# Moving the opening's second round of query/key turns into the slot schedule of the first group

A Trainium2 kernel in raw Bass, reviewed for correctness before it was run.

## The reference

~~~python
import numpy as np
import jax
import jax.numpy as jnp
def _softmax(x, axis=-1):
    return jax.nn.softmax(x, axis=axis)
def _gelu(x):
    return jax.nn.gelu(x, approximate=True)
def _silu(x):
    return jax.nn.silu(x)
def _sigmoid(x):
    return jax.nn.sigmoid(x)
def _layernorm(x, axis=-1, eps=1e-05):
    m = jnp.mean(x, axis=axis, keepdims=True)
    v = jnp.var(x, axis=axis, keepdims=True)
    return (x - m) / jnp.sqrt(v + eps)
def _scatter_add(tgt, idx, src, axis=0):
    return tgt.at[idx].add(src)
def _segment_sum(src, seg, n):
    return jax.ops.segment_sum(src, seg, n)
kernel_name = 'mk_xattn_ffn_d1_seqx_r4_aa7a8a'
def setup_inputs(seed: int=0):
    np.random.seed(seed)
    _w = jnp.asarray
    def _rec_inputs():
        import jax
        import jax.numpy as jnp
        _rk = jax.random.key(seed)
        x = -4.161e-06 + 1 * jax.random.normal(jax.random.fold_in(_rk, 1), (4, 512, 512), jnp.float32)
        _lenS = 512 - jax.random.randint(jax.random.fold_in(_rk, 7), (4,), 0, max(1, 512 // 4) + 1, jnp.int32)
        _lenS2 = 512 - jax.random.randint(jax.random.fold_in(_rk, 8), (4,), 0, max(1, 512 // 4) + 1, jnp.int32)
        _ctx_2048P = jax.random.normal(jax.random.fold_in(_rk, 11), (4, 16, 512), jnp.float32)
        _ctx_2048c = jax.random.dirichlet(jax.random.fold_in(_rk, 511), 0.3 * jnp.ones((16,), jnp.float32), (4, 512))
        _ctx_2048t = jnp.einsum('bsk,bkd->bsd', _ctx_2048c, _ctx_2048P)
        _ctx_2048t = _ctx_2048t * jax.lax.rsqrt(jnp.mean(jnp.square(_ctx_2048t)) + 1e-12) * 0.953939
        ctx_2048 = -0.000192764 + 0.999654 * (_ctx_2048t + 0.3 * jax.random.normal(jax.random.fold_in(_rk, 611), (4, 512, 512), jnp.float32))
        return (x, ctx_2048)
    x, ctx_2048 = _rec_inputs()
    def _L0_xattn_setup():
        import jax, jax.numpy as jnp
        import numpy as np
        FP8_MAX = 448.0
        EPS = 1e-05
        def _fp8_roundtrip(x):
            return x.astype(jnp.float8_e4m3fn).astype(jnp.float32)
        def _div_clamp_fp8(x, scale):
            y = jnp.clip(x.astype(jnp.float32) / scale, -FP8_MAX, FP8_MAX)
            y = y.astype(jnp.bfloat16).astype(jnp.float32)
            return _fp8_roundtrip(y)
        def _ln(x, w, b):
            mu = jnp.mean(x, axis=-1, keepdims=True)
            var = jnp.mean(jnp.square(x - mu), axis=-1, keepdims=True)
            return (x - mu) * jax.lax.rsqrt(var + EPS) * w + b
        def _fp8_linear_pertensor(x, wq, w_scale, in_scale):
            xq = _div_clamp_fp8(x, in_scale)
            return jnp.einsum('bsi,oi->bso', xq * in_scale, wq) * w_scale
        def _gqa(q, k, v):
            scale = 1.0 / np.sqrt(q.shape[-1])
            scores = jnp.einsum('bsghd,btgd->bghst', q, k) * scale
            p = jax.nn.softmax(scores, axis=-1)
            return jnp.einsum('bghst,btgd->bsghd', p, v)
        key = jax.random.key(seed)
        ks = jax.random.split(key, 8)
        B, S, SC, H, NH, G, D = (2, 512, 128, 512, 16, 8, 128)
        def qw(k, out_f, in_f):
            w = jax.random.normal(k, (out_f, in_f), jnp.float32) * 0.02
            sc = jnp.max(jnp.abs(w)) / FP8_MAX
            return (_fp8_roundtrip(w / sc), sc.astype(jnp.float32))
        wq, wq_s = qw(ks[0], NH * D, H)
        wqx, wqx_s = qw(ks[1], NH * D, H)
        wk, wk_s = qw(ks[2], G * D, H)
        wv, wv_s = qw(ks[3], G * D, H)
        wproj, wp_s = qw(ks[4], H, 2 * NH * D)
        return {'hidden_states': jax.random.normal(ks[5], (B, S, H), jnp.float32), 'cond': jax.random.normal(ks[6], (B, SC, H), jnp.float32), 'ln_w': jnp.ones((H,), jnp.float32), 'ln_b': jnp.zeros((H,), jnp.float32), 'wq': wq, 'wq_scale': wq_s, 'q_in_scale': jnp.full((H,), 0.05, jnp.float32), 'wqx': wqx, 'wqx_scale': wqx_s, 'qx_in_scale': jnp.full((H,), 0.05, jnp.float32), 'wk': wk, 'wk_scale': wk_s, 'k_in_scale': jnp.full((H,), 0.05, jnp.float32), 'wv': wv, 'wv_scale': wv_s, 'v_in_scale': jnp.full((H,), 0.05, jnp.float32), 'w_kv_x': jax.random.normal(ks[7], (2 * G * D, H), jnp.float32) * 0.02, 'qln_w': jnp.ones((D,), jnp.float32), 'qln_b': jnp.zeros((D,), jnp.float32), 'kln_w': jnp.ones((D,), jnp.float32), 'kln_b': jnp.zeros((D,), jnp.float32), 'qxln_w': jnp.ones((D,), jnp.float32), 'qxln_b': jnp.zeros((D,), jnp.float32), 'kxln_w': jnp.ones((D,), jnp.float32), 'kxln_b': jnp.zeros((D,), jnp.float32), 'wproj': wproj, 'proj_w_scale': wp_s, 'proj_in_scale': jnp.asarray(0.05, jnp.float32), 'proj_smooth': jnp.full((2 * NH * D,), 0.05, jnp.float32)}
    _L0_xattn_all = _L0_xattn_setup()
    _L0_xattn_in = {k: v for k, v in _L0_xattn_all.items() if k in ('ln_w', 'ln_b', 'wq', 'wq_scale', 'q_in_scale', 'wqx', 'wqx_scale', 'qx_in_scale', 'wk', 'wk_scale', 'k_in_scale', 'wv', 'wv_scale', 'v_in_scale', 'w_kv_x', 'qln_w', 'qln_b', 'kln_w', 'kln_b', 'qxln_w', 'qxln_b', 'kxln_w', 'kxln_b', 'wproj', 'proj_w_scale', 'proj_in_scale', 'proj_smooth')}
    del _L0_xattn_all
    def _L0_ffn_setup():
        import jax, jax.numpy as jnp
        import numpy as np
        DIM = 512
        HID = 1408
        ZERO_POINT = 128.0
        def _qlinear(x, wq, scale):
            W = (wq.astype(jnp.float32) - ZERO_POINT) * scale[:, None]
            return jnp.einsum('bsd,hd->bsh', x, W)
        key = jax.random.key(seed)
        ks = jax.random.split(key, 7)
        B, S = (4, 512)
        sg = jax.random.uniform(ks[1], (HID,)) * (0.02 / np.sqrt(DIM)) + 0.0001
        su = jax.random.uniform(ks[3], (HID,)) * (0.02 / np.sqrt(DIM)) + 0.0001
        sd = jax.random.uniform(ks[5], (DIM,)) * (0.02 / np.sqrt(HID)) + 0.0001
        return {'x': jax.random.normal(ks[0], (B, S, DIM), dtype=jnp.float32), 'wq_gate': jax.random.randint(ks[2], (HID, DIM), 0, 64, dtype=jnp.int32), 's_gate': sg, 'wq_up': jax.random.randint(ks[4], (HID, DIM), 0, 64, dtype=jnp.int32), 's_up': su, 'wq_down': jax.random.randint(ks[6], (DIM, HID), 0, 64, dtype=jnp.int32), 's_down': sd}
    _L0_ffn_all = _L0_ffn_setup()
    _L0_ffn_in = {k: v for k, v in _L0_ffn_all.items() if k in ('wq_gate', 's_gate', 'wq_up', 's_up', 'wq_down', 's_down')}
    del _L0_ffn_all
    return {'x': x, 'ctx_2048': ctx_2048, 'L0_xattn_ln_w': _L0_xattn_in['ln_w'], 'L0_xattn_ln_b': _L0_xattn_in['ln_b'], 'L0_xattn_wq': _L0_xattn_in['wq'], 'L0_xattn_wq_scale': _L0_xattn_in['wq_scale'], 'L0_xattn_q_in_scale': _L0_xattn_in['q_in_scale'], 'L0_xattn_wqx': _L0_xattn_in['wqx'], 'L0_xattn_wqx_scale': _L0_xattn_in['wqx_scale'], 'L0_xattn_qx_in_scale': _L0_xattn_in['qx_in_scale'], 'L0_xattn_wk': _L0_xattn_in['wk'], 'L0_xattn_wk_scale': _L0_xattn_in['wk_scale'], 'L0_xattn_k_in_scale': _L0_xattn_in['k_in_scale'], 'L0_xattn_wv': _L0_xattn_in['wv'], 'L0_xattn_wv_scale': _L0_xattn_in['wv_scale'], 'L0_xattn_v_in_scale': _L0_xattn_in['v_in_scale'], 'L0_xattn_w_kv_x': _L0_xattn_in['w_kv_x'], 'L0_xattn_qln_w': _L0_xattn_in['qln_w'], 'L0_xattn_qln_b': _L0_xattn_in['qln_b'], 'L0_xattn_kln_w': _L0_xattn_in['kln_w'], 'L0_xattn_kln_b': _L0_xattn_in['kln_b'], 'L0_xattn_qxln_w': _L0_xattn_in['qxln_w'], 'L0_xattn_qxln_b': _L0_xattn_in['qxln_b'], 'L0_xattn_kxln_w': _L0_xattn_in['kxln_w'], 'L0_xattn_kxln_b': _L0_xattn_in['kxln_b'], 'L0_xattn_wproj': _L0_xattn_in['wproj'], 'L0_xattn_proj_w_scale': _L0_xattn_in['proj_w_scale'], 'L0_xattn_proj_in_scale': _L0_xattn_in['proj_in_scale'], 'L0_xattn_proj_smooth': _L0_xattn_in['proj_smooth'], 'L0_ffn_wq_gate': _L0_ffn_in['wq_gate'], 'L0_ffn_s_gate': _L0_ffn_in['s_gate'], 'L0_ffn_wq_up': _L0_ffn_in['wq_up'], 'L0_ffn_s_up': _L0_ffn_in['s_up'], 'L0_ffn_wq_down': _L0_ffn_in['wq_down'], 'L0_ffn_s_down': _L0_ffn_in['s_down']}
def reference(x, ctx_2048, L0_xattn_ln_w, L0_xattn_ln_b, L0_xattn_wq, L0_xattn_wq_scale, L0_xattn_q_in_scale, L0_xattn_wqx, L0_xattn_wqx_scale, L0_xattn_qx_in_scale, L0_xattn_wk, L0_xattn_wk_scale, L0_xattn_k_in_scale, L0_xattn_wv, L0_xattn_wv_scale, L0_xattn_v_in_scale, L0_xattn_w_kv_x, L0_xattn_qln_w, L0_xattn_qln_b, L0_xattn_kln_w, L0_xattn_kln_b, L0_xattn_qxln_w, L0_xattn_qxln_b, L0_xattn_kxln_w, L0_xattn_kxln_b, L0_xattn_wproj, L0_xattn_proj_w_scale, L0_xattn_proj_in_scale, L0_xattn_proj_smooth, L0_ffn_wq_gate, L0_ffn_s_gate, L0_ffn_wq_up, L0_ffn_s_up, L0_ffn_wq_down, L0_ffn_s_down):
    import jax
    import jax.numpy as jnp
    def _L0_xattn_ref(hidden_states, cond, ln_w, ln_b, wq, wq_scale, q_in_scale, wqx, wqx_scale, qx_in_scale, wk, wk_scale, k_in_scale, wv, wv_scale, v_in_scale, w_kv_x, qln_w, qln_b, kln_w, kln_b, qxln_w, qxln_b, kxln_w, kxln_b, wproj, proj_w_scale, proj_in_scale, proj_smooth):
        import jax, jax.numpy as jnp
        import numpy as np
        FP8_MAX = 448.0
        EPS = 1e-05
        def _fp8_roundtrip(x):
            return x.astype(jnp.float8_e4m3fn).astype(jnp.float32)
        def _div_clamp_fp8(x, scale):
            y = jnp.clip(x.astype(jnp.float32) / scale, -FP8_MAX, FP8_MAX)
            y = y.astype(jnp.bfloat16).astype(jnp.float32)
            return _fp8_roundtrip(y)
        def _ln(x, w, b):
            mu = jnp.mean(x, axis=-1, keepdims=True)
            var = jnp.mean(jnp.square(x - mu), axis=-1, keepdims=True)
            return (x - mu) * jax.lax.rsqrt(var + EPS) * w + b
        def _fp8_linear_pertensor(x, wq, w_scale, in_scale):
            xq = _div_clamp_fp8(x, in_scale)
            return jnp.einsum('bsi,oi->bso', xq * in_scale, wq) * w_scale
        def _gqa(q, k, v):
            scale = 1.0 / np.sqrt(q.shape[-1])
            scores = jnp.einsum('bsghd,btgd->bghst', q, k) * scale
            p = jax.nn.softmax(scores, axis=-1)
            return jnp.einsum('bghst,btgd->bsghd', p, v)
        b, s, _ = hidden_states.shape
        sc = cond.shape[1]
        d = qln_w.shape[0]
        nh = wq.shape[0] // d
        g = wk.shape[0] // d
        hpg = nh // g
        ln_out = _ln(hidden_states, ln_w, ln_b)
        q = _fp8_linear_pertensor(ln_out, wq, wq_scale, q_in_scale).reshape(b, s, g, hpg, d)
        q = _ln(q, qln_w, qln_b)
        k = _fp8_linear_pertensor(ln_out, wk, wk_scale, k_in_scale).reshape(b, s, g, d)
        k = _ln(k, kln_w, kln_b)
        v = _fp8_linear_pertensor(ln_out, wv, wv_scale, v_in_scale).reshape(b, s, g, d)
        core = _gqa(q, k, v).reshape(b, s, nh * d)
        qx = _fp8_linear_pertensor(ln_out, wqx, wqx_scale, qx_in_scale).reshape(b, s, g, hpg, d)
        qx = _ln(qx, qxln_w, qxln_b)
        kvx = jnp.einsum('bsi,oi->bso', cond, w_kv_x)
        kx, vx = jnp.split(kvx, 2, axis=-1)
        kx = _ln(kx.reshape(b, sc, g, d), kxln_w, kxln_b)
        vx = vx.reshape(b, sc, g, d)
        xout = _gqa(qx, kx, vx).reshape(b, s, nh * d)
        cat = jnp.concatenate([core, xout], axis=-1)
        catq = _div_clamp_fp8(cat, proj_smooth)
        return jnp.einsum('bsi,oi->bso', catq, wproj) * (proj_in_scale * proj_w_scale)
    def _L0_ffn_ref(x, wq_gate, s_gate, wq_up, s_up, wq_down, s_down):
        import jax, jax.numpy as jnp
        import numpy as np
        DIM = 512
        HID = 1408
        ZERO_POINT = 128.0
        def _qlinear(x, wq, scale):
            W = (wq.astype(jnp.float32) - ZERO_POINT) * scale[:, None]
            return jnp.einsum('bsd,hd->bsh', x, W)
        gate = _qlinear(x, wq_gate, s_gate)
        gate = jax.nn.silu(gate)
        up = _qlinear(x, wq_up, s_up)
        return _qlinear(gate * up, wq_down, s_down)
    x = x + _L0_xattn_ref(_layernorm(x, axis=-1), ctx_2048, L0_xattn_ln_w, L0_xattn_ln_b, L0_xattn_wq, L0_xattn_wq_scale, L0_xattn_q_in_scale, L0_xattn_wqx, L0_xattn_wqx_scale, L0_xattn_qx_in_scale, L0_xattn_wk, L0_xattn_wk_scale, L0_xattn_k_in_scale, L0_xattn_wv, L0_xattn_wv_scale, L0_xattn_v_in_scale, L0_xattn_w_kv_x, L0_xattn_qln_w, L0_xattn_qln_b, L0_xattn_kln_w, L0_xattn_kln_b, L0_xattn_qxln_w, L0_xattn_qxln_b, L0_xattn_kxln_w, L0_xattn_kxln_b, L0_xattn_wproj, L0_xattn_proj_w_scale, L0_xattn_proj_in_scale, L0_xattn_proj_smooth)
    x = x + _L0_ffn_ref(_layernorm(x, axis=-1), L0_ffn_wq_gate, L0_ffn_s_gate, L0_ffn_wq_up, L0_ffn_s_up, L0_ffn_wq_down, L0_ffn_s_down)
    return x
_drawn_inputs = setup_inputs
def setup_inputs(seed=0):
    import zlib
    import numpy as np
    out = dict(_drawn_inputs(seed))
    spreads = {'L0_xattn_ln_w': (1.0, 0.6),
     'L0_xattn_ln_b': (0.0, 0.1),
     'L0_xattn_q_in_scale': (0.05000000074505806, 0.6),
     'L0_xattn_qx_in_scale': (0.05000000074505806, 0.6),
     'L0_xattn_k_in_scale': (0.05000000074505806, 0.6),
     'L0_xattn_v_in_scale': (0.05000000074505806, 0.6),
     'L0_xattn_qln_w': (1.0, 0.6),
     'L0_xattn_qln_b': (0.0, 0.8),
     'L0_xattn_kln_w': (1.0, 0.6),
     'L0_xattn_kln_b': (0.0, 0.8),
     'L0_xattn_qxln_w': (1.0, 0.6),
     'L0_xattn_qxln_b': (0.0, 0.692),
     'L0_xattn_kxln_w': (1.0, 0.6),
     'L0_xattn_kxln_b': (0.0, 0.8),
     'L0_xattn_proj_smooth': (0.05000000074505806, 0.2)}
    factors = {'L0_ffn_s_up': 2.936, 'L0_ffn_s_down': 3.076}
    for name, (base, spread) in spreads.items():
        noise = np.random.default_rng([zlib.crc32(name.encode()), seed]).standard_normal(out[name].shape)
        drawn = base * np.exp(spread * noise) if base else spread * noise
        out[name] = jnp.asarray(drawn.astype(out[name].dtype))
    for name, factor in factors.items():
        out[name] = (out[name] * factor).astype(out[name].dtype)
    return out
~~~

## The kernel before

This version passed the check below.

Parts that the change does not touch are left out, as marked.

~~~python
import itertools
from contextlib import ExitStack
import numpy as np
import concourse.bass as bass
from concourse import mybir
F32 = mybir.dt.float32
BF16 = mybir.dt.bfloat16
I16 = mybir.dt.int16
I32 = mybir.dt.int32
ALU = mybir.AluOpType
ACT = mybir.ActivationFunctionType
AX_X = mybir.AxisListType.X
P = 128
B, T, DM = 4, 512, 512
NTOK = B * T
G, D = 8, 128
HPG = 2
NH = G * HPG
CH = DM // P
TT = T // P
HID = 1408
HC = HID // P
SETS = 4
GW = 8 * D
WP_HALF = 2 * NH // 2
HEADS = 2 * HPG
UNITS = HEADS * TT
TILES = 2 * TT
EPS = 1e-5
FP8_MAX = 448.0
ZERO_POINT = 128.0
EXPONENT = 0x7F80
MIN_BINADE = 2.0 ** -6
KEEP4 = 24.0
MAX_BINADE = 256.0
PP_BUFS = 4
PT_BUFS = 4
FREE = 1
W_FREE = 2
QUANT_STEPS = 4
WP_CASTS, FFN_CASTS = 4, 5
COLS = {}
# ... lines 43 to 46 left out
NCOLS = sum(n for _, n in COLS.values())
def block_kernel(nc, x, ctx_t, w_group, w_proj, w_ffn, cols, s_down, out):
# ... lines 49 to 52 left out
    heads_dram = nc.dram_tensor("quantised_heads", (B, G, P, HEADS * T), BF16, kind="Internal").ap()
    packed = nc.dram_tensor("packed_weights", (P, (G * HEADS + HC) * DM + CH * 2 * HID), BF16, kind="Internal").ap()
    smooth_dram = nc.dram_tensor("inverse_smooth", (G, HEADS * D), F32, kind="Internal").ap()
    stack = ExitStack()
    with stack:
        def sb(name, shape, dt):
            return stack.enter_context(nc.sbuf_tensor(name, shape, dt))
        def psum(name):
            return stack.enter_context(nc.psum_tensor(name, [P, 512], F32))
        def sem(name):
            return stack.enter_context(nc.semaphore(name))
# ... lines 64 to 110 left out
        RB = (SETS + 2) * CH * T
        PART, PAR = CH * GW, 2 * CH * GW
# ... lines 113 to 118 left out
        W_FIRST = B * RB
# ... lines 120 to 159 left out
        pt = carve([PT_BUFS, 2 * TT, P], BF16)
        qn = carve([TILES, 3 * D], F32)
        heads_n = carve([2, T], BF16)
        heads_t = carve([HEADS, T], BF16)
# ... lines 164 to 180 left out
        IN_BANKS = [*ps_o, ps_y]
        ps_up = ps_o
        EARLY_BANKS = [*ps_pj, ps_qt]
        OUT_BANKS = [*EARLY_BANKS, ps_s[1]]
        START_BANKS = [*ps_pj, *ps_s]
# ... lines 186 to 270 left out
        LN_STEPS = 2 * TT
        ACT_FIRST = 2
        CTX_DIRECT = 2
        LATE_FROM = 2
        LATE_SLOTS = (7, 10, 13, 15, 17, 20, 23, 25, 27, 30)
        CTX_SLOTS = (2, 3, 4, 5, 7, 12, 22, 30)
# ... lines 277 to 279 left out
        GU_AT = G * HEADS * DM
        WD_AT = GU_AT + CH * 2 * HID
        WP_PIECES = G * HEADS // 2
        WD_PIECES = -(-HC // 2)
        WP_CUT = GU_AT // WP_CASTS
        FFN_CUT = -(-(CH * 2 * HID + HC * DM) // FFN_CASTS)
        SLOTS = B * UNITS
        GROUP_TILES = B * TILES
        GROUP_HEADS = B * HEADS
        MAX_LAG, EXP_LAG, LO_LAG, TURN_LAG = 1, 1, 1, 3
        PV_LAG, Y_LAG, HEAD_LAG, STORE_LAG = 5, 6, 10, 12
        SQ_LAG, VAR_LAG, QN_LAG = 1, 1, 2
        QT_SLOTS = (10, 12, 14)
        QK_LAG, FULL_LAG, REST_LAG = 0, 1, 3
        QUANT_LAG, QUANT_END_LAG = 6, 9
        SCALE_CUTS = (0, 1, 4, 5, 7)
        FIRST_PREP = {"sums": (6, 16, 26, 37), "scale0": (8, 18, 28, 38), "scale1": (9, 19, 29, 39),
                      "scale2": (10, 20, 31, 41), "scale3": (11, 21, 32, 42), "hi0": (12, 22, 33, 43),
                      "hi1": (13, 23, 34, 44), "lo": (14, 24, 36, 46)}
        PREP = {"sums": 3, "scale0": 6, "scale1": 7, "scale2": 10, "scale3": 11, "hi0": 14, "hi1": 14, "lo": 15}
        PREP_BASE = (-20, -4, 12, 28)
        EARLY_LOADS, HALF_STEP = 2, 2
        LOAD_BASE = (-32, -16, 0, 16)
        FIRST_LOADS = {CH + 2: 19, CH + 3: 30, 2 * CH: 42, 2 * CH + 1: 52}
        SMOOTH_SLOT = 36
        UNIT_FREE = PV_LAG
        TAIL = 4 + STORE_LAG
        HEADS_FIRST, HEADS_PIECES = SLOTS - UNITS + 3, 2 * G
        CLIP_FIRST = HEADS_FIRST + 1
        OUT_FIRST = HEADS_FIRST + 2
        NEXT_HEADS, NEXT_CLIP = SLOTS + 3, SLOTS + 7
        SUM_SLOTS = (SLOTS + 6, SLOTS + 6, SLOTS + 8)
        NEXT_CUTS = (0, 22, 26, G * HEADS)
        EARLY_TILES, OUT_PAIR, DRAIN_STEP, THIRD_LAG = 3, HEADS // 2, 16, 4
        X_FIRST, X_DONE = WP_PIECES, WP_PIECES + TT
        GU_DONE = X_DONE + CH * 2 * HID // GW
        LAST_AT = SLOTS * (G - 1)
        TAIL_AT = [LAST_AT - SLOTS + 52 + 2 * n for n in range(WP_PIECES // 2)]
        TAIL_AT += [LAST_AT + 4 + 19 * n // 10 for n in range(GU_DONE - WP_PIECES // 2)]
        TAIL_AT += [LAST_AT + SLOTS + 6 + n for n in range(WD_PIECES)]
        OFFSET_LAG = 6
        def out_list(slot):
            p = slot - OUT_FIRST
            if p < 0:
                return []
            if p < HEADS_PIECES:
                pairs = [(tt, OUT_PAIR * p + i) for tt in range(2) for i in range(OUT_PAIR)]
                late = [max(q - THIRD_LAG, 0) * G * HEADS // (HEADS_PIECES - THIRD_LAG) for q in (p, p + 1)]
                return pairs + [(2, f) for f in range(*late)]
            at = DRAIN_STEP * (p - HEADS_PIECES)
            return [(EARLY_TILES, f) for f in range(at, min(at + DRAIN_STEP, G * HEADS))]
        def slots(last):
            return range(SLOTS + (TAIL if last else 0))
        def unit_at(slot, lag, first):
            u = slot - lag
            return [u] if u < SLOTS and (u >= 0 or not first) else []
        def head_at(slot, lag, first):
            u = slot - lag - (TT - 1)
            return [u // TT] if u % TT == 0 and u < SLOTS and (u >= 0 or not first) else []
        def tile_at(slot, lag, first, last):
            k, odd = divmod(slot - lag - 1, 2)
            n = GROUP_TILES - TILES if last else GROUP_TILES
            return [k] if not odd and k < n and (k >= 0 or not first) else []
        def turn_at(slot, lag, first, last):
            n = GROUP_TILES // TT - (2 if last else 0)
            at = [divmod(slot - lag - first_slot, 2 * TT) for first_slot in QT_SLOTS]
            return [(q, j) for j, (q, rest) in enumerate(at) if rest == 0 and q < n and (q >= 0 or not first)]
        def prep_at(g, slot, step):
            at = SLOTS * g + slot
            found = [CH + c for c in range(CH) if at == FIRST_PREP[step][c]]
            return found + [CH * t + c for t in range(2, G) for c in range(CH)
                            if at == SLOTS * (t - 1) + PREP_BASE[c] + PREP[step]]
        def load_at(n):
            return FIRST_LOADS.get(n, SLOTS * (n // CH - 1) + LOAD_BASE[n % CH])
        def tile_place(k):
            return (k // TILES + 1) % 2, k % TILES
        OPENING_PIECES = CH + 2 * (B - 1) - 1
        def pieces_until(b):
            return CH + 2 * b + (b == B - 1)
        def at_start(t):
            return isinstance(t, int) and t < TILES
        HEAD_OF_TURN = (2, 0, 1)
        GROUP_TURNS = 3 * GROUP_TILES // TT
        def quad_place(q):
            return (q // 2 + 1) % 2, q % 2
        def smooth_rows_of(group_index, head):
            return rsmooth[:, bass.ds((group_index % 2) * (HEADS * D) + head * D, D)]
        def tile_bank(i, t):
            return START_BANKS[i % len(START_BANKS)] if at_start(t) else ps_pj[i % 2]
        def tail_piece(n):
            if n < WP_PIECES:
                r = (2 * n + WP_HALF) % (2 * WP_HALF)
                return packed[:, r * DM:r * DM + GW], wp_rows(r, 2).rearrange("p r n -> p (r n)")
            if n < X_DONE:
                return x_tiles[0][:, n - X_FIRST], x_res[:, n - X_FIRST]
            if n < GU_DONE:
                at = GW * (n - X_DONE)
                return packed[:, GU_AT + at:GU_AT + at + GW], wgu.rearrange("p c n -> p (c n)")[:, at:at + GW]
            at = GW * (n - GU_DONE)
            end = min(at + GW, HC * DM)
            return packed[:, WD_AT + at:WD_AT + end], wd.rearrange("p c n -> p (c n)")[:, at:end]
        def home_free(n):
            if n < WP_PIECES // 2:
                return GROUP_TILES * (G - 1)
            if n < X_DONE:
                return GROUP_TILES * (G - 1) + TILES
            if n < GU_DONE:
                return GROUP_TILES * (G - 1) + 2 * TILES
            return GROUP_TILES * (G - 1) + 3 * TILES
        def tail_waits(n):
            return [(tail_in[0], 16 * ((n + 1) // 2)), (tail_in[1], 16 * (n // 2))]
        block = stack.enter_context(nc.Block())
        @block.sync
        def _(sp):
            for first in (w_loaded, heads_stored, *out_stored):
                sp.sem_inc(first, 16 * FREE)
            sp.dma_start(col[:], cols).then_inc(cols_in, 16)
# ... lines 397 to 463 left out
            def group(g, first, last):
                for slot in slots(last):
                    for u in unit_at(slot, TURN_LAG, first):
                        sp.wait_ge(plo_done, SLOTS * g + u + 1)
                        sp.sem_inc(waited_sp, 1)
                        if not first or u >= PT_BUFS:
                            sp.wait_ge(pv_done, SLOTS * g + u - PT_BUFS + 1)
                            sp.sem_inc(waited_sp, 1)
# ... lines 472 to 476 left out
                    if SLOTS * g + slot in TAIL_AT:
                        tail_load(TAIL_AT.index(SLOTS * g + slot))
                    if last and HEADS_FIRST <= slot < HEADS_FIRST + HEADS_PIECES:
                        load_heads(slot - HEADS_FIRST)
                    if last and NEXT_HEADS <= slot < NEXT_HEADS + 2:
                        load_next_heads(slot - NEXT_HEADS)
                    if slot == SMOOTH_SLOT and not last:
                        sp.wait_ge(y_done, SLOTS * g + UNIT_FREE)
                        rows = smooth_dram[bass.ds(g + 1, 1)].rearrange("o n -> (o n)").partition_broadcast(P)
                        sp.dma_start(rsmooth[:, bass.ds(((g + 1) % 2) * (HEADS * D), HEADS * D)], rows).then_inc(smooth_in, 16)
                    for H in head_at(slot, HEAD_LAG, first):
                        sp.wait_ge(heads_done, GROUP_HEADS * g + H + 1)
                        sp.sem_inc(waited_sp, 1)
                        if not first or H >= HEADS:
                            sp.wait_ge(heads_stored, 16 * (GROUP_HEADS * g + H - HEADS + 1 + FREE))
                            sp.sem_inc(waited_sp, 1)
# ... lines 493 to 522 left out
        def _(pe):
# ... lines 524 to 540 left out
            def project(b, i, half, par, t):
                c0 = i % TT
                tok = slice(c0 * P, (c0 + 1) * P)
                dst = tile_bank(i, t)
                if half == 0 and at_start(t):
                    if t >= len(START_BANKS):
                        pe.wait_ge(qn_done, t + 1 - len(START_BANKS))
                elif half == 0:
                    pe.wait_ge(qn_done, t - 1)
                cross = i >= TT
                jobs = []
                if not cross:
                    jobs.append((0, 256, [(xq[b][:, 0, c, tok], c, part) for c in range(CH) for part in range(2)]))
                    jobs.append((256, 128, [(xq[b][:, 2, c, tok], c, part) for c in range(CH) for part in range(2)]))
                    jobs.append((384, 128, [(xq[b][:, 3, c, tok], c, part) for c in range(CH) for part in range(2)]))
                else:
                    jobs.append((0, 256, [(xq[b][:, 1, c, tok], c, part) for c in range(CH) for part in range(2)]))
                    jobs.append((256, 256, [(ctx_hi[b][:, c, tok], c, part) for c in range(CH) for part in range(2)] +
                                           [(ctx_lo[b][:, c, tok], c, 0) for c in range(CH)]))
                for at, n, terms in (jobs[:1] if half == 0 else jobs[1:]):
                    for k, (lhs, c, part) in enumerate(terms):
                        last = mm(dst[:, at:at + n], lhs, w_at(par, part, c, cross * 512 + at, n),
                                  start=(k == 0), stop=(k == len(terms) - 1))
                if half == 1:
                    last.then_inc(proj_done, 1)
            def out_matmul(bank, tt, f):
                last = mm(bank[:], heads_in[:, f // HEADS, f % HEADS, tt * P:(tt + 1) * P], wp_rows(f, 1)[:, 0],
                          start=(f == 0), stop=(f == G * HEADS - 1))
                if f == G * HEADS - 1:
                    last.then_inc(pj_done, 1)
            def turn_qk(q, j, n, tiles):
                if j == 0:
                    pe.wait_ge(qn_done, tiles)
                pe.wait_ge(full_done, n)
                h = HEAD_OF_TURN[j]
                for i in range(TT):
                    last = tr(ps_qt[:, i * P:(i + 1) * P], qn[:, q % 2 * TT + i, h * D:(h + 1) * D], ident[:])
                last.then_inc(qt_done, 1)
            pe.wait_ge(w_ready, CH + W_FREE)
            pe.wait_ge(xq_done, pieces_until(0))
            for i in range(TILES):
                if i == TT:
                    pe.wait_ge(ctx_lo_done, 1)
                for half in range(2):
                    project(0, i, half, 0, i)
                for c in {TT + 1: (0,), TT + 2: (1, 2)}.get(i, ()):
                    turn_in(B - 1, c)
            turn_qk(0, 0, 0, TT)
            turn_in(B - 1, CH - 1)
            turn_qk(0, 1, 1, TT)
            turn_qk(0, 2, 2, TT)
            for j in range(3):
                turn_qk(1, j, 3 + j, TILES)
            def group(g, first, last):
                for slot in slots(last):
                    for u in unit_at(slot, PV_LAG, first):
                        b, cross = u // UNITS, u // TT % HEADS // HPG
                        pe.wait_ge(pt_landed[u % PT_BUFS], 16 * SLOTS // PT_BUFS * g + 16 * (u // PT_BUFS + 1))
                        pe.wait_ge(y_done, SLOTS * g + u - 1 + UNIT_FREE)
                        acc = ps_o[u % 2][:, 0:D + 1]
                        for tc in range(TT):
                            vh, vl = v_hi[:, b % 2, cross, tc, 0:D + 1], v_lo[:, b % 2, cross, tc]
                            ph, pl = pt[:, u % PT_BUFS, tc], pt[:, u % PT_BUFS, TT + tc]
                            mm(acc, ph, vh, start=(tc == 0), stop=False)
                            mm(acc[:, 0:D], ph, vl, start=False, stop=False)
                            last_mm = mm(acc, pl, vh, start=False, stop=(tc == TT - 1))
                        last_mm.then_inc(pv_done, 1)
                    for u in unit_at(slot, 0, first):
                        b, head, qt = u // UNITS, u // TT % HEADS, u % TT
                        cross, hh = head // HPG, head % HPG
                        turns = GROUP_TURNS * g + 3 * (2 * b + cross)
                        if qt == 0:
                            pe.wait_ge(qklo_done, turns + 1)
                            pe.wait_ge(full_done, turns + 2 + hh)
                        if not first or u >= 2:
                            pe.wait_ge(exp_done, SLOTS * g + u - 1)
                        qs = slice(qt * P, (qt + 1) * P)
                        q_h, q_l = qk_hi[:, b % 2, cross, hh, qs], qk_lo[:, b % 2, cross, hh, qs]
                        k_h, k_l = qk_hi[:, b % 2, cross, 2], qk_lo[:, b % 2, cross, 2]
                        mm(ps_s[u % 2][:], q_h, k_h, start=True, stop=False)
                        mm(ps_s[u % 2][:], q_h, k_l, start=False, stop=False)
                        if qt == 0:
                            pe.wait_ge(qklo_done, turns + 2 + hh)
                        mm(ps_s[u % 2][:], q_l, k_h, start=False, stop=True).then_inc(s_done, 1)
                    for q, j in turn_at(slot, 0, first, last):
                        turn_qk(q, j, GROUP_TURNS * g + 3 * (2 + q) + j, GROUP_TILES * g + TT * (3 + q))
                    for tt, f in out_list(slot) if last else ():
                        if tt == 0 and f == 0:
                            for landed, count in tail_waits(WP_PIECES):
                                pe.wait_ge(landed, count)
                            pe.wait_ge(qn_done, GROUP_TILES * G)
                        if tt == 2 and f == 0:
                            pe.wait_ge(full_done, GROUP_TURNS * G)
                        if tt == 0 and f % OUT_PAIR == 0:
                            pe.wait_ge(clipped, f // OUT_PAIR + 1)
                        if tt == EARLY_TILES and f == 0:
                            pe.wait_ge(exp_done, SLOTS * G)
                        out_matmul(OUT_BANKS[tt], tt, f)
                    k, half = slot // 2, slot % 2
                    if k < (GROUP_TILES - TILES if last else GROUP_TILES):
                        b, i = k // TILES, k % TILES
                        if k == GROUP_TILES - TILES and half == 0:
                            pe.wait_ge(w_ready, CH * g + 2 * CH + W_FREE)
                        if first and b + 1 < B and i == 0 and half == 0:
                            pe.wait_ge(xq_done, pieces_until(b + 1))
                        if first and b + 1 < B and i == TT and half == 1:
                            pe.wait_ge(ctx_lo_done, ctx_pieces(b + 1))
                        project((b + 1) % B, i, half, (g + 1) % 2 if b == B - 1 else g % 2, GROUP_TILES * g + TILES + k)
            for g in range(G):
                group(g, g == 0, g == G - 1)
# ... lines 651 to 665 left out
            def turn_z(b, tt):
                if isinstance(b, int) and b == 0:
                    pe.wait_ge(first_z, tt + 1)
                elif tt == 0:
# ... lines 670 to 725 left out
        def _(act):
# ... lines 727 to 734 left out
            def weight_hi(par, c, count, half=None):
                act.wait_ge(w_scaled, count)
                act.sem_inc(waited_act, 1)
                at, end = (half * GW // 2, (half + 1) * GW // 2) if half is not None else (0, GW)
                done = a(w_par(par, c * GW + at, end - at), raw(c)[:, at:end], ACT.Copy)
                if half != 0:
# ... lines 741 to 785 left out
            def head_norm(i, t, turns):
                act.wait_ge(vlo_done, t + 1)
                act.wait_ge(rstd_done, t + 1)
                if not isinstance(t, int) or t >= TILES:
                    act.wait_ge(qt_done, turns)
                for h in range(3):
                    hs = slice(h * D, (h + 1) * D)
                    last = a(qn[:, i, hs], tile_bank(i, t)[:, hs], ACT.Copy, scale=head_rstd[:, i % 2, h:h + 1])
                last.then_inc(qn_done, 1)
            def qk_columns(q, j):
                cross = q % 2
                if j == 0:
                    return qscaled[:, 4 + cross:5 + cross], c_("kxln_b") if cross else c_("kln_b")
                return qscaled[:, 2 * cross:2 * cross + 1], qscaled[:, 2 * cross + 1:2 * cross + 2]
            def qk_high(q, j, n):
                act.wait_ge(qt_done, n + 1)
                b, cross = quad_place(q)
                w, bias = qk_columns(q, j)
                a(qk_hi[:, b, cross, HEAD_OF_TURN[j]], ps_qt[:], ACT.Identity, bias=bias, scale=w)
            def qk_whole(q, j, n):
                if not isinstance(n, int) or n >= 2:
                    act.wait_ge(qklo_done, n - 1)
                w, bias = qk_columns(q, j)
                a(qk_full[:, (q + j) % 2], ps_qt[:], ACT.Identity, bias=bias, scale=w).then_inc(full_done, 1)
            def qk_part(q, j, n):
                qk_high(q, j, n)
                qk_whole(q, j, n)
            def tile_in(i):
                squares(i, i)
                v_part(0, i, i)
            def norm_in(i):
                head_norm(i, i, 0)
            tile_in(0)
            scale_in(2, 3)
            tile_in(1)
            norm_in(0)
            tile_in(2)
            norm_in(1)
            tile_in(3)
            normalise(3)
            norm_in(2)
            norm_in(3)
            tile_in(4)
            scale_in(3, 0)
            tile_in(5)
            norm_in(4)
            scale_in(3, 1)
            tile_in(6)
            norm_in(5)
            qk_part(-2, 0, 0)
            tile_in(7)
            norm_in(6)
            ctx_part(1)
            qk_part(-2, 1, 1)
            norm_in(7)
            qk_part(-2, 2, 2)
            scale_in(3, 2)
            qk_part(-1, 0, 3)
            scale_in(3, 3)
            qk_part(-1, 1, 4)
            ctx_part(2)
            qk_part(-1, 2, 5)
            ctx_part(3)
            act.wait_ge(xq_done, OPENING_PIECES)
            act.wait_ge(ctx_lo_done, CTX_DIRECT)
            def group(g, first, last):
                for slot in slots(last):
                    for k in tile_at(slot, SQ_LAG, first, last):
                        b, i = tile_place(k)
                        t = GROUP_TILES * g + TILES + k
                        squares(i, t)
                        v_part(b, i, t)
                    for q, j in turn_at(slot, FULL_LAG, first, last):
                        qk_whole(q, j, GROUP_TURNS * g + 3 * (2 + q) + j)
                    for half in range(2 if first else 0):
                        for n in prep_at(g, slot, f"hi{half}"):
                            if n >= 2 * CH:
                                continue
                            if n == CH and half == 0:
                                act.wait_ge(ctx_lo_done, ctx_pieces(2))
                            if n == CH + 2 and half == 0:
                                act.wait_ge(xq_done, pieces_until(B - 1))
                            weight_hi(n // CH % 2, n % CH, n + 1, half)
                    for u in unit_at(slot, EXP_LAG, first):
                        act.wait_ge(max_done, SLOTS * g + u + 1)
                        if not first or u >= 2:
                            act.wait_ge(plo_done, SLOTS * g + u - 1)
                        a(p_exp[:, u % 2], ps_s[u % 2][:], ACT.Exp, bias=neg_max[:, u % 4:u % 4 + 1])
                        if not first or u >= PP_BUFS:
                            act.wait_ge(pt_landed[u % PT_BUFS], 16 * SLOTS // PT_BUFS * g + 16 * (u // PT_BUFS))
                        a(pp[:, u % PP_BUFS, 0], ps_s[u % 2][:], ACT.Exp, bias=neg_max[:, u % 4:u % 4 + 1])\
                            .then_inc(exp_done, 1)
                    for k in tile_at(slot, QN_LAG, first, last):
                        head_norm(tile_place(k)[1], GROUP_TILES * g + TILES + k, GROUP_TURNS * g + 3 * (1 + k // TT))
                    for q, j in turn_at(slot, QK_LAG, first, last):
                        qk_high(q, j, GROUP_TURNS * g + 3 * (2 + q) + j)
            for g in range(G):
                group(g, g == 0, g == G - 1)
            def finish(b):
                for tt in range(TT):
                    act.wait_ge(z3t_done, TT * b + tt + 1)
                    a(zt_hi[:, :, tt * P:(tt + 1) * P], ps_zt[tt % 2].rearrange("p (c t) -> p c t", c=CH), ACT.Copy)\
                        .then_inc(zthi_done, 1)
                def h_part(m):
                    act.wait_ge(hid_done, HC * b + m + 1)
                    a(h_hi[:, m], hid[:, m % 2], ACT.Copy).then_inc(hhi_done, 1)
                for m in range(HC):
                    act.wait_ge(gate_done, HC * b + m + 1)
                    if m >= 2:
                        act.wait_ge(hid_done, HC * b + m - 1)
                    a(silu[:, m % 2], ps_pj[m % 2][:], ACT.Silu, scale=c_("s_gate", m)).then_inc(silu_done, 1)
                    if m >= 1:
                        h_part(m - 1)
                h_part(HC - 1)
            with act.Fori(0, B) as b:
                finish(b)
        @block.gpsimd
        def _(pool):
            nc.gpsimd.memset(ident[:], 0.0).then_inc(ident_zero, 1)
            pool.wait_ge(ident_zero, 1)
            nc.gpsimd.affine_select(out=ident[:], in_=ident[:], compare_op=ALU.not_equal, fill=1.0, base=0,
                                    pattern=[[-1, P]], channel_multiplier=1).then_inc(const_ready, 1)
            nc.gpsimd.memset(minus_half[:], -0.5).then_inc(const_ready, 1)
            tt_ = nc.gpsimd.tensor_tensor
            def power(n):
                pool.wait_ge(ln_var, n + 1)
                return tt_(rstd[:], spread[:], minus_half[:, 0:TT], ALU.pow)
            def cast(n):
                if n < WP_CASTS:
                    cols_of = slice(WP_CUT * n, WP_CUT * (n + 1))
                    src, dst = w_proj[:, cols_of], packed[:, cols_of]
                else:
                    at = FFN_CUT * (n - WP_CASTS)
                    end = min(at + FFN_CUT, CH * 2 * HID + HC * DM)
                    src, dst = w_ffn[:, at:end], packed[:, GU_AT + at:GU_AT + end]
                nc.gpsimd.dma_start(dst, src).then_inc(cast_out[n], 16)
            pool.wait_ge(const_ready, 2)
            power(0).then_inc(ln_rstd, 1)
            for b in range(1, B):
                if b >= 2:
                    pool.wait_ge(ln_z, b)
                power(b).then_inc(ln_pow, 1)
                pool.wait_ge(ln_pow, b)
                tt_(shift[:], neg_mean[:], rstd[:], ALU.mult).then_inc(ln_rstd, 1)
                if b == 2:
                    for n in range(WP_CASTS + FFN_CASTS):
                        cast(n)
            def head_power(i, t):
                pool.wait_ge(red_done, t + 1)
                tt_(head_rstd[:, i % 2, 0:3], sq_sum[:, i % 2, 0:3], minus_half[:, 0:3], ALU.pow).then_inc(rstd_done, 1)
            def qk_rest(q, j, n):
                pool.wait_ge(full_done, n + 1)
                b, cross = quad_place(q)
                h = HEAD_OF_TURN[j]
                tt_(qk_lo[:, b, cross, h], qk_full[:, (q + j) % 2], qk_hi[:, b, cross, h], ALU.subtract)\
                    .then_inc(qklo_done, 1)
            for i in range(TILES):
                head_power(i, i)
                if i == TILES - 2:
                    qk_rest(-2, 0, 0)
            qk_rest(-2, 1, 1)
            qk_rest(-2, 2, 2)
            for j in range(3):
                qk_rest(-1, j, 3 + j)
            def group(g, first, last):
                for slot in slots(last):
                    for q, j in turn_at(slot, REST_LAG, first, last):
                        qk_rest(q, j, GROUP_TURNS * g + 3 * (2 + q) + j)
                    for u in unit_at(slot, LO_LAG, first):
                        pool.wait_ge(exp_done, SLOTS * g + u + 1)
                        tt_(pp[:, u % PP_BUFS, 1], p_exp[:, u % 2], pp[:, u % PP_BUFS, 0], ALU.subtract)\
                            .then_inc(plo_done, 1)
                    for k in tile_at(slot, VAR_LAG, first, last):
                        head_power(tile_place(k)[1], GROUP_TILES * g + TILES + k)
            for g in range(G):
                group(g, g == 0, g == G - 1)
            with pool.Fori(0, B) as b:
                power(B + b).then_inc(ln_rstd, 1)
                for m in range(HC):
                    pool.wait_ge(hhi_done, HC * b + m + 1)
                    tt_(h_lo[:, m], hid[:, m % 2], h_hi[:, m], ALU.subtract).then_inc(hlo_done, 1)
        @block.vector
        def _(dve):
            v = nc.vector
            dve.sem_inc(w_ready, W_FREE)
            dve.sem_inc(y_done, UNIT_FREE)
            v.memset(v_hi[:, :, :, :, D:D + 2].rearrange("p a b c n -> p (a b c) n"), 1.0)
            v.memset(centre[:], 1.0 / D).then_inc(ones_set, 1)
            dve.wait_ge(ones_set, 1)
            dve.wait_ge(cols_in, 16)
            v.reciprocal(rscale, c_("in_scale", 0, SETS * CH)).then_inc(ones_set, 1)
            v.reciprocal(inv_smooth[:], c_("smooth", 0, G * HEADS)).then_inc(smooth_inverted, 1)
            v.tensor_tensor(pscale[:], c_("proj_in"), c_("proj_w"), ALU.mult)
            for k, (name, factor) in enumerate((("qln_w", 1.0), ("qln_b", D ** -0.5), ("qxln_w", 1.0), ("qxln_b", D ** -0.5),
                                                ("kln_w", D ** 0.5), ("kxln_w", D ** 0.5))):
                v.tensor_scalar(qscaled[:, k:k + 1], c_(name), factor, None, ALU.mult)
            v.memset(w_sum[:], 0.0)
            v.memset(centre[:, 3:4], 0.0)
            v.memset(centre[:, 7:8], 0.0)
            v.memset(sq[:, :, D:D + 2], D * EPS)
            v.memset(wscale[:], 1.0).then_inc(ones_set, 1)
            dve.wait_ge(ones_set, 3)
            for s in range(SETS):
                sets = slice(s * CH, (s + 1) * CH)
                v.tensor_tensor(ln_scale[:, sets], c_("ln_w", 0, CH), rscale[:, sets], ALU.mult)
                v.tensor_tensor(ln_bias[:, sets], c_("ln_b", 0, CH), rscale[:, sets], ALU.mult)
            for k, s in ((0, 0), (1, 0), (2, 2), (3, 3), (4, 1), (5, 1)):
                last = v.tensor_scalar(wscale[:].rearrange("p (c k) -> p c k", k=8)[:, :, k], c_("in_scale", s * CH, CH),
                                       c_("w_scale", s), None, ALU.mult)
            last.then_inc(scales_ready, 1)
            dve.wait_ge(scales_ready, 1)
            for c in range(ACT_FIRST, CH):
                v.scalar_tensor_tensor(wcentre[:, 8 * c:8 * c + 8], wscale[:, 8 * c:8 * c + 8], -1.0, centre[:],
                                       ALU.mult, ALU.mult).then_inc(wcentre_set, 1)
# ... lines 1000 to 1201 left out
            def group(g, first, last):
                for slot in slots(last):
# ... lines 1204 to 1210 left out
                    for u in unit_at(slot, Y_LAG, first):
# ... lines 1212 to 1216 left out
                        v.scalar_tensor_tensor(y[:, H % 2, qt * D:(qt + 1) * D], ps_o[u % 2][:, 0:D],
                                               r_sum[:, u % 4:u % 4 + 1],
                                               smooth_rows_of(g + H // GROUP_HEADS, H % HEADS), ALU.mult, ALU.mult)\
                            .then_inc(y_done, 1)
                    for n, at in enumerate(CTX_SLOTS if first else ()):
                        if slot == at:
                            ctx_piece(CTX_DIRECT + n // CH, n % CH)
                    for n, at in enumerate(LATE_SLOTS if first else ()):
                        if slot == at:
                            quantise_late(LATE_FROM + n // (QUANT_STEPS + 1), n % (QUANT_STEPS + 1))
                    for n in prep_at(g, slot, "sums"):
                        weight_sums(n % CH, n + 1)
                    if last and CLIP_FIRST <= slot < CLIP_FIRST + HEADS_PIECES:
                        clip_piece(slot - CLIP_FIRST)
                    for tt in range(EARLY_TILES):
                        if last and slot == SUM_SLOTS[tt]:
                            first_sum(tt)
                    if last and slot == NEXT_CLIP:
                        for landed in early_in:
                            dve.wait_ge(landed, 16)
                        view = early_heads.rearrange("p g h t -> p (g h t)")
                        v.tensor_scalar(view, view, FP8_MAX, -FP8_MAX, ALU.min, ALU.max).then_inc(early_clipped, 1)
                    for H in head_at(slot, QUANT_END_LAG, first):
                        dve.wait_ge(total_done, GROUP_HEADS * g + H + 1)
                        if not first or H >= 2:
                            dve.wait_ge(turned[H % 2], 16 * GROUP_HEADS // 2 * g + 16 * (H // 2))
                        v.scalar_tensor_tensor(heads_n[:, H % 2], ps_y[:], -KEEP4, summed, ALU.mult, ALU.add)\
# ... lines 1244 to 1263 left out
                    for k in tile_at(slot, VAR_LAG, first, last):
                        head_squares(tile_place(k)[1], GROUP_TILES * g + TILES + k)
                        v_rest(*tile_place(k), GROUP_TILES * g + TILES + k)
            for g in range(G):
                group(g, g == 0, g == G - 1)
# ... lines 1269 to 1288 left out
            def hidden(b, clip_next):
                for m in range(HC):
# ... lines 1291 to 1294 left out
                    v.scalar_tensor_tensor(hid[:, m % 2], ps_up[m % 2][:], c_("s_up", m), silu[:, m % 2],
                                           ALU.mult, ALU.mult).then_inc(hid_done, 1)
                    if m == HC // 2 and clip_next is not None:
                        clip_heads(clip_next)
            def output_and_turn(b):
# ... lines 1300 to 1324 left out
def kernel(**inputs):
# ... lines 1326 to 1364 left out
    args = [nc.dram_tensor(n, v.shape, mybir.dt.from_np(v.dtype), kind="ExternalInput").ap() for n, v in arrays.items()]
    out = nc.dram_tensor("out", (NTOK, DM), F32, kind="ExternalOutput").ap()
# ... lines 1367 to 1370 left out
~~~

## The change

The opening turns two quads of normalised query/key tiles before the group loop starts, although the second quad (q = -1) is first used by unit 8. The change drops those three turns from the TensorE, ScalarE and GpSimd openings and lets `turn_at` yield q = -1 in the first group. They then run at slots 2, 4 and 6 with the same lags as every later quad. The opening gets shorter, and the work overlaps the first units.

~~~diff
--- before.py
+++ after.py
@@ -342,9 +342,9 @@
             return [k] if not odd and k < n and (k >= 0 or not first) else []
         def turn_at(slot, lag, first, last):
             n = GROUP_TILES // TT - (2 if last else 0)
             at = [divmod(slot - lag - first_slot, 2 * TT) for first_slot in QT_SLOTS]
-            return [(q, j) for j, (q, rest) in enumerate(at) if rest == 0 and q < n and (q >= 0 or not first)]
+            return [(q, j) for j, (q, rest) in enumerate(at) if rest == 0 and q < n and (q >= -1 or not first)]
         def prep_at(g, slot, step):
             at = SLOTS * g + slot
             found = [CH + c for c in range(CH) if at == FIRST_PREP[step][c]]
             return found + [CH * t + c for t in range(2, G) for c in range(CH)
@@ -588,10 +588,8 @@
             turn_qk(0, 0, 0, TT)
             turn_in(B - 1, CH - 1)
             turn_qk(0, 1, 1, TT)
             turn_qk(0, 2, 2, TT)
-            for j in range(3):
-                turn_qk(1, j, 3 + j, TILES)
             def group(g, first, last):
                 for slot in slots(last):
                     for u in unit_at(slot, PV_LAG, first):
                         b, cross = u // UNITS, u // TT % HEADS // HPG
@@ -839,13 +837,10 @@
             qk_part(-2, 1, 1)
             norm_in(7)
             qk_part(-2, 2, 2)
             scale_in(3, 2)
-            qk_part(-1, 0, 3)
             scale_in(3, 3)
-            qk_part(-1, 1, 4)
             ctx_part(2)
-            qk_part(-1, 2, 5)
             ctx_part(3)
             act.wait_ge(xq_done, OPENING_PIECES)
             act.wait_ge(ctx_lo_done, CTX_DIRECT)
             def group(g, first, last):
@@ -944,10 +939,8 @@
                 if i == TILES - 2:
                     qk_rest(-2, 0, 0)
             qk_rest(-2, 1, 1)
             qk_rest(-2, 2, 2)
-            for j in range(3):
-                qk_rest(-1, j, 3 + j)
             def group(g, first, last):
                 for slot in slots(last):
                     for q, j in turn_at(slot, REST_LAG, first, last):
                         qk_rest(q, j, GROUP_TURNS * g + 3 * (2 + q) + j)
~~~

## The check

The check is the build for the chip, then a run in the instruction-level simulator with its race detector on. The run must end, and the outputs must be finite and agree with the reference within bounds. The ways it can end:

A. it passes
B. a data race: two accesses to the same memory (SBUF, PSUM or DRAM) that nothing orders, a PSUM bank conflict among them
C. a semaphore race: a wait that different increments can meet, or an increment or clear that is not ordered with a wait and can change what the wait sees
D. deadlock or hang: instructions wait on each other for ever, whether the build finds the cycle, the simulator stops, or the run times out
E. NaN or inf turns up in an output or on the way
F. wrong values: finite, but they differ from the reference by more than the check allows
G. a read of memory that was never written or still holds another tile's data, or an access out of bounds
H. the build refuses the kernel: no space, an operand or instruction that the hardware rules do not allow, or a check of the builder such as low-precision accumulation
I. the chip stops the program with an error

## The review, before the run

**Schedule and indices.** With q = -1, `divmod(slot - lag - first_slot, 8)` gives rest 0 at slots 2, 4 and 6 plus the lag.
- TensorE turns and ScalarE `qk_high` run at 2, 4, 6; `qk_whole` at 3, 5, 7; GpSimd `qk_rest` at 5, 7, 9.
- `GROUP_TURNS * g + 3 * (2 + q) + j` gives n = 3, 4, 5, and `TT * (3 + q)` gives 8. Both match the removed calls.
- `-1 % 2` is 1, as in `turn_qk(1, ...)`, and `quad_place(-1)` is still (0, 1).

**Counts.** `qt_done`, `full_done` and `qklo_done` each still get one increment per turn, in order, from one engine. Unit 8 waits for `qklo_done` 4 and `full_done` 5, then `qklo_done` 5. These come from GpSimd slot 5, ScalarE slot 5 and GpSimd slot 7. Unit 12 needs 6, from GpSimd slot 9. No cycle found: this is the steady pattern shifted by 8 slots.

**qn.** The late turns read `qn[4..7]`. The next writer is `head_norm` for k = 4 at slot 11, which waits for `qt_done` 6. Safe.

**ps_qt and qk_full.** `turn_qk` waits `full_done >= n`, and `qk_whole` follows `qk_high` on ScalarE. `qk_whole` for n = 3 waits `qklo_done` 2. Safe.

**head_rstd and ps_pj.** `project` for t = 8 waits `qn_done` 7 and t = 9 waits 8. These cover the earlier tiles in `ps_pj` and, through `red_done`, the `head_rstd` slots. Safe.

**ps_s, the least trusted place.** In the opening, `tile_bank` uses `START_BANKS = [*ps_pj, *ps_s]`, so tile 6 sits in `ps_s[0]` and tile 7 in `ps_s[1]`. `head_norm` reads columns 0:384 of the bank on ScalarE. Units 0 and 1 then overwrite the same banks with `mm(ps_s[u % 2][:], q_h, k_h, start=True, ...)`. The `exp_done` wait is skipped for them by `if not first or u >= 2`.

Before the change, the removed `turn_qk(1, 0, 3, TILES)` executed `pe.wait_ge(qn_done, tiles)` with 8, ahead of slot 0. That wait also released both `ps_s` banks. It now happens at slot 2, after units 0 and 1.

What TensorE still waits for before unit 1:
- `turn_qk(0, 0, 0, TT)`: `qn_done` 4.
- `turn_qk(0, 2, 2, TT)` and unit 0: `full_done` 2. On ScalarE this is `qk_part(-2, 1, 1)`, which follows `norm_in(6)` but precedes `norm_in(7)`. Unit 0 on `ps_s[0]` is therefore covered.
- Unit 0: `qklo_done` 2, from GpSimd `qk_rest(-2, 1, 1)`. It follows `head_power(7)` but not `norm_in(7)`.
- `project` in slot 0: `qn_done` t - 1 = 7, which is tile 6 only, and `xq_done` 6 for the quantised input of batch 1. The visible code gives that no link to `norm_in(7)`.
- Unit 1 itself has qt = 1 and u < 2, so it adds no wait.

The eighth `qn_done` and the third `full_done` are the first counts that prove `norm_in(7)` finished. Both are first awaited at slot 2. Unit 1's write to `ps_s[1]` is thus unordered against ScalarE's read of tile 7. The hidden `turn_in(B - 1, CH - 1)` cannot supply the order: it precedes `turn_qk(0, 1, 1, TT)`, whose `qt_done` ScalarE needs before it reaches `norm_in(7)`.

By rough timing the read probably ends first: three 128-column activations run against a GpSimd subtract plus eight matmuls. Values may therefore be right in simulation, with only the race detector objecting. The Trainium skill's PSUM page says a TensorE write overlapping a ScalarE read in one bank and quadrant is a collision, and the hardware does not arbitrate it.

**Numerics, shapes, space.** No arithmetic, operand or allocation changes.

Chances: A 0.11, B 0.80, C 0.02, D 0.03, E 0.01, F 0.01, G 0.01, H 0.005, I 0.005.

Forecast: B

## The result

The version failed with a data race.

~~~text
PsumBankConflict: PSUM bank conflict (core 0): PE WRITE(ps_s1) and the earlier Activation READ(ps_s1) both use PSUM bank 1, partitions 0-31, and nothing orders them: the earlier instruction is Activation instruction #133 and engine PE is only synchronized with Activation instructions through #130. Two engines may not access one 2048-byte PSUM bank within the same 32-partition quadrant at the same time, reads included and whether or not their bytes overlap (here partitions 0-127 on Activation and 0-127 on PE): the bank is one single-ported RAM per partition and the hardware does not arbitrate. On trn2 the NEFF runs to completion and NRT reports TRAINIUM_NC_ERROR_TYPE_PSUM_COLLISION (NRT_EXEC_COMPLETED_WITH_ERR, code 1004), a colliding read can return corrupted data and a colliding Activation or DVE write is mostly dropped; measured for every pairing of a PE write, an Activation read or write and a DVE read or write in one block, clean across quadrants and across banks. Order the two with a semaphore wait, or put them on different banks. (neuron-cc's scheduler fences such pairs, in a pass concourse does not run; Tile serializes the accesses to each PSUM bank.)
Prior Instruction I-22317 : ACT Activation out=[dt.float32@local_set+16256:[[19360, 128], [1, 128]]] in=[dt.float32@ps_s1_set+256:[[512, 128], [1, 128]], 0, dt.float32@head_rstd_set+6:[[8, 128], [1, 1]], 0] func=ActivationFunctionType.Copy  update:S[qn_done]++1
Current Instruction I-4365 :  PE Matmult out=[dt.float32@ps_s1_set:[[512, 128], [1, 512]]] in=[dt.bfloat16@local_set+1024:[[38720, 128], [1, 512]], dt.bfloat16@local_set+128:[[38720, 128], [1, 128]]] start_tensor_calc=True stop_tensor_calc=False tile_size=(128, 128) tile_position=(0, 0) 
~~~

## The repair

A later version passed the same check. Against the failing version:

~~~diff
--- before.py
+++ after.py
@@ -583,18 +583,19 @@
                     pe.wait_ge(ctx_lo_done, 1)
                 for half in range(2):
                     project(0, i, half, 0, i)
                 for c in {TT + 1: (0,), TT + 2: (1, 2)}.get(i, ()):
                     turn_in(B - 1, c)
             turn_qk(0, 0, 0, TT)
             turn_in(B - 1, CH - 1)
             turn_qk(0, 1, 1, TT)
             turn_qk(0, 2, 2, TT)
+            pe.wait_ge(qn_done, TILES)
             def group(g, first, last):
                 for slot in slots(last):
                     for u in unit_at(slot, PV_LAG, first):
                         b, cross = u // UNITS, u // TT % HEADS // HPG
                         pe.wait_ge(pt_landed[u % PT_BUFS], 16 * SLOTS // PT_BUFS * g + 16 * (u // PT_BUFS + 1))
                         pe.wait_ge(y_done, SLOTS * g + u - 1 + UNIT_FREE)
                         acc = ps_o[u % 2][:, 0:D + 1]
                         for tc in range(TT):
                             vh, vl = v_hi[:, b % 2, cross, tc, 0:D + 1], v_lo[:, b % 2, cross, tc]
~~~

## Why

**The fault.** In the opening, `tile_bank` spreads the eight start tiles over `START_BANKS = [*ps_pj, *ps_s]`, so tiles 3 and 7 use `ps_s[1]`. ScalarE reads columns 0:384 of that bank in `head_norm`. Unit 1 of the first group then overwrites all 512 columns with `mm(ps_s[u % 2][:], q_h, k_h, start=True, stop=False)`. Its own guard, `if not first or u >= 2`, skips units 0 and 1, so the order has to come from an earlier wait on TensorE.

Before the change that wait was inside `turn_qk(1, 0, 3, TILES)`. For `j == 0` the helper executes `pe.wait_ge(qn_done, tiles)` with the value 8, ahead of slot 0. The change moves this turn to slot 2, and the wait moves with it. Units 0 and 1 now run before it.

**How the message comes about.** The prior instruction reads `ps_s1_set+256` with `head_rstd_set+6` and increments `qn_done`. Column 256 is h = 2. Offset 6 in a row of 8 fits an odd tile with h = 2, reading `head_rstd` as two slots of four. Tile 3 is already covered: `project` for tile 7 waits for `qn_done` 4. So this is the last activation of `norm_in(7)`.

The PE operands at `local_set+128` and `+1024` fit `qt` = 1 of the first query head and the key at index 2, if `qk_hi` starts at offset 0. That is unit 1.

On ScalarE the code order is `norm_in(6)`, `ctx_part(1)`, `qk_part(-2, 1, 1)`, `norm_in(7)`. TensorE knows `full_done` 2 from `turn_qk(0, 2, 2, TT)`, and `qn_done` 7 from the slot 0 `project`. The later of the two in ScalarE's order is `full_done` 2, set by the last activation of `qk_part(-2, 1, 1)`. The three activations of `norm_in(7)` follow it. This matches "only synchronized with Activation instructions through #130" and a conflict at #133. The numbering is inferred from code order; the tool does not name the trips.

Unit 0 is covered, since tile 6 used `ps_s[0]` and `norm_in(6)` precedes #130.

**The repair.** It adds one line, `pe.wait_ge(qn_done, TILES)`, before the group loop. The count reaches 8 only when `norm_in(7)` has completed, so every start tile's `head_norm` read precedes unit 0. `head_norm` also waits for `vlo_done`, so the V work counted there for tile 7 is ordered too.

This cures the fault: it is a real order between reader and writer, and the same wait value the passing version had in that place. It should add no cycle, because the TensorE instructions that `norm_in(7)` visibly depends on, tile 7's `project` and the turn for n = 1, precede the new wait. The later version passed.

**What is unrelated.** The repair leaves the new bound `q >= -1`, the three turns' slots, and the removed ScalarE and GpSimd calls as they were. With the one line added the check passes, so it shows no other fault in moving the turns.

**Not settled.** The run reports one conflict. It does not show whether output values would have differed.

## On a chip

The Trainium skill's page on PSUM states that a TensorE write and a ScalarE read of one bank and quadrant at the same time raise an error with status 1004, and that colliding reads mostly return wrong data. Here the simulator placed the read before the write, so harm on a chip depends on whether the two overlap there or the write comes first, which nothing shown measures; no order in the program prevents it.

## The review in hindsight

The review forecast B and named the pair the tool reported: unit 1's write to `ps_s[1]` against ScalarE's read of tile 7.

The deciding step was to ask what else the removed opening calls had done. It found that `turn_qk(1, 0, 3, TILES)` carried `pe.wait_ge(qn_done, tiles)` with 8, and that this wait also released both `ps_s` banks. It then listed waits that TensorE still passes before unit 1 and compared them with ScalarE's own order. The last of them in that order, `full_done` 2, comes just before `norm_in(7)`, which fits the point where the tool says the synchronization ends.

It separated unit 0 from unit 1 correctly. It also expected the read to finish first in simulated time, and the message calls the read the earlier instruction. No flaw that bears on the forecast shows. Its clearance of counts, `qn`, `ps_qt` and `head_rstd` fits the pass after a one-line repair.

## What to carry to other kernels

When a call is moved later, list the waits inside it and ask which other buffers they were protecting. A wait written for one operand may be the only release of an unrelated PSUM bank.

Look hardest at the first trips, where guards such as `if not first or u >= 2` skip the steady-state wait. There, for each engine that reads a reused bank in the opening, find a count that proves its last read is done, and check that the writer's engine waits for it, directly or through another wait, before its first write.
